# A change to a kernel

A Trainium2 kernel in raw Bass. Each change is traced through the code before it is run; then its result is given, and at the end why.

## The inputs

From the reference program:

~~~python
kernel_name = 'mk_xattn_ffn_d1_seqx_r2_d8b2bf'
~~~

The reference program's inputs, by name, type and shape:

~~~text
x: float32 [8, 512, 512]
ctx_1024: float32 [8, 512, 512]
L0_xattn_Wq: float32 [512, 512]
L0_xattn_bq: float32 [512]
L0_xattn_Wk: float32 [512, 512]
L0_xattn_bk: float32 [512]
L0_xattn_Wv: float32 [512, 512]
L0_xattn_bv: float32 [512]
L0_xattn_Wo: float32 [512, 512]
L0_xattn_bo: float32 [512]
L0_ffn_w1: float32 [2048, 512]
L0_ffn_b1: float32 [2048]
L0_ffn_w2: float32 [512, 2048]
L0_ffn_b2: float32 [512]
~~~

## The kernel

This version passes the check below. Parts that the changes do not touch are left out, as marked.

~~~python
import math
from contextlib import ExitStack
import concourse.bass as bass
from concourse import mybir
ALU = mybir.AluOpType
ACT = mybir.ActivationFunctionType
AX = mybir.AxisListType
F32, F32R, BF16 = mybir.dt.float32, mybir.dt.float32r, mybir.dt.bfloat16
I32, U8, I8 = mybir.dt.int32, mybir.dt.uint8, mybir.dt.int8
BYTES = {F32: 4, F32R: 4, I32: 4, BF16: 2, U8: 1, I8: 1}
P = 128
HALF = 64
# ... lines 13 to 17 left out
class Count:
    def __init__(self, sem):
        self.sem, self.before, self.inside, self.turns = sem, 0, 0, 0
    def loop(self, i, first, each):
        self.each, self.first = each, first
        self.before, self.inside, self.turns = self.before + self.inside - first * each, 0, i * each
    def end(self, trips):
        assert self.inside == self.each, (self.inside, self.each)
        self.before, self.inside, self.turns = self.before + self.each * (self.first + trips), 0, 0
    def link(self, eng, instruction):
        instruction.then_inc(self.sem, 1)
        self.inside += 1
        eng.wait_ge(self.sem, self.turns + (self.before + self.inside))
def build(nc, x, ctx_in, wq, bq, wk, bk, wv, bv, wo, bo, w1, b1, w2, b2, out):
    B, S, D = x.shape
    F = w1.shape[0]
    DK = D // HEADS
    KT = D // P
    HG = P // DK
    TT = S // P
    FT = F // P
    NT = B * TT
# ... lines 40 to 48 stand in the diff
    fill_back = {1: [("O", 1)], 2: [("O", 2)], 3: [("O", 3)]}
    fill_first = {0: [("v", 3), ("k", 1)], 1: [("q", 1)], 2: [("v", 2)], 3: [("K", 2)]}
    small_first = {13: [("Wo", 0), ("Wo", 1)], 14: [("Wo", 2), ("Wo", 3)]}
    fill_next = {7: [("V", 0)], 8: [("V", 1)], 9: [("V", 2)], 10: [("V", 3)], 11: [("K", 0)], 12: [("K", 1)],
                 13: [("Q", 0)], 14: [("Q", 1)]}
    fill_small = {5 + t: [("C", t)] for t in range(TT)} | {9 + t: [("X", t)] for t in range(TT)}
# ... lines 55 to 70 left out
    def batch_uses(b):
        return [use for u in range(UN) for use in small_uses(b, u) + main_uses(b, u)]
    def is_back(u, use):
        return use in fill_back.get(u, [])
# ... lines 75 to 81 stand in the diff
                 + [(B, use) for use in ends])
    ring_number = {pair: i for i, pair in enumerate(ring_uses)}
    assert len(ring_number) == len(ring_uses)
    def count(uses, kinds):
        return len([use for use in uses if use[0][0] in kinds])
    def number(kinds, b, use):
        return len([1 for _, (kind, _) in ring_uses[:ring_number[b, use]] if kind[0] in kinds])
    BEFORE_GROUPS = count(before_loop, GROUPS)
    BEFORE_OTHERS = count(before_loop, OTHERS)
    ALL_OTHERS = len([1 for _, (kind, _) in ring_uses if kind[0] in OTHERS])
    def ring_place(b, use):
        return (ring_number[b, use] - len(before_loop)) % RING
    with ExitStack() as stack:
        def sem(name):
            return stack.enter_context(nc.semaphore(name))
        start = (nc.sbuf_base + 31) // 32 * 32
        at = [start]
        def sb(name, shape, dt, where=None):
            size = (math.prod(shape[1:]) * BYTES[dt] + 31) // 32 * 32
            here = at[0] if where is None else where
            if where is None:
                at[0] += size
            return nc.alloc_sbuf_tensor_at(name, shape, dt, offset=here)
        ident = sb("ident", [P, P], F32)
# ... lines 106 to 108 left out
        bq_c, bq_s, bk_c = (sb(n, [P, KT], F32) for n in ("bq_c", "bq_s", "bk_c"))
# ... lines 110 to 116 left out
        W, WT_at = {}, {}
        for n in "qkvo":
            WT_at[n] = at[0]
            W[n] = [sb(f"W{n}T_{part}", [P, KT, D], F32R) for part in ("hi", "lo")]
        xT_at = at[0]
        xT = [sb(f"xT_{part}", [P, KT, S], F32R) for part in ("hi", "lo")]
        cT = [sb(f"cT_{part}", [P, KT, S], F32R) for part in ("hi", "lo")]
# ... lines 124 to 127 left out
        vN = sb("v", [P, 2, TT, D], F32)
        probs = sb("probs", [P, 4, HG, P], F32)
        pT = sb("pT", [P, 3, HG * P], F32)
        attn_at = at[0]
        aT = [sb(f"aT_{part}", [P, KT, S], F32R) for part in ("hi", "lo")]
# ... lines 133 to 138 left out
        neg_max = sb("neg_max", [P, 4, HG], F32)
        row_sum = sb("row_sum", [P, 4, HG], F32)
        recip = sb("recip", [P, 4, HG], F32)
        stats6 = sb("stats6", [P, TT, 6], F32)
        mean_var = sb("mean_var", [P, TT, 2], F32)
        rs_v = sb("rs_v", [P, TT], F32)
        rs_y = sb("rs_y", [P, TT], I32)
        rs_t = sb("rs_t", [P, TT], F32)
        rs_mh = sb("rs_mh", [P, TT], F32)
# ... lines 148 to 211 left out
        W2_FREE = kept_places.index(x_nat_at + 2 * D * 4) // STAYS
# ... lines 213 to 215 left out
        x1_res = sb("x1_res", [P, 2, TT, D], F32, spare_at)
        ORDER = [B - 1] + list(range(B - 1))
        banks = stack.enter_context(nc.psum_tensor("banks", [P, 8, 512], F32))
        score_bank = [banks[:, h, :] for h in range(HG)]
# ... lines 220 to 226 stand in the diff
            return (banks_67 + banks_45)[number] if number < TT else banks_67[number % 2]
        def sum_bank(k, t):
            return banks[:, k % 2 * TT + t, :]
        LAST_TILES = 5
        W2_PARTS, W2_AHEAD = KT * FT // 4, 4
        h_dram = nc.dram_tensor("h_groups", (B - 1, FT // 4, P, max(GROUP), S), F32, kind="Internal").ap()
        x1_dram = nc.dram_tensor("x1_rows", (NT, P, D), F32, kind="Internal").ap()
        w_in = {n: sem(f"w_in_{n}") for n in "qkvo"}
        small_in = sem("small_in")
        bv_in, bo_in = sem("bv_in"), sem("bo_in")
        x_in = sem("x_in")
        c_in = sem("c_in")
        res_in = [sem(f"res_in{t}") for t in range(TT)]
        x1_out = [sem(f"x1_out{t}") for t in range(TT)]
        ident_zero = sem("ident_zero")
# ... lines 242 to 252 stand in the diff
        band_ready = sem("band_ready")
        max_ready = sem("max_ready")
        exps_ready = sem("exps_ready")
        recip_ready = sem("recip_ready")
# ... lines 257 to 273 left out
        x1_res_in = [[sem(f"x1_res_in{i}_{t}") for t in range(TT)] for i in range(2)]
# ... lines 275 to 290 left out
        h_back = [[sem(f"h_back{g}_{q}") for q in range(QT)] for g in range(2)]
# ... lines 292 to 302 left out
        def _(sp):
            def load_wrapping(dst, b, signal):
                sp.dma_start(dst[0:HALF], x_rows(b, S - HALF, HALF)).then_inc(signal, 16)
                sp.dma_start(dst[HALF:P], x_rows(b, 0, HALF)).then_inc(signal, 16)
            def x_rows(b, first, n):
                return x[bass.ds(b, 1), first:first + n, :].rearrange("b r d -> (b r) d")
            def c_rows(b, t):
                return ctx_in[bass.ds(b, 1), t * P:(t + 1) * P, :].rearrange("b r d -> (b r) d")
            def load_x(b):
                load_wrapping(x_nat[:, 0, :], b, x_in)
                sp.dma_start(x_nat[:, 1:TT, :],
                             x[bass.ds(b, 1), HALF:S - HALF, :].rearrange("b (t p) d -> p (b t) d", p=P)
                             ).then_inc(x_in, 16)
# ... lines 316 to 322 left out
                    sp.dma_start(res[:, t, :], x_rows(b, t * P - HALF, P)).then_inc(res_in[t], 16)
            def store_x1(b, t):
                sp.wait_ge(x1_ready, b * TT + (t + 1))
# ... lines 326 to 337 stand in the diff
            sp.dma_start(bo_row[:, :], bo.partition_broadcast(P)).then_inc(bo_in, 16)
            for t in range(TT):
                load_res(0, t)
# ... lines 341 to 350 left out
            def batch(b, first, last):
                if b < KT:
                    load_w2_rows(b)
                if not first:
# ... lines 355 to 365 left out
                if last:
# ... lines 367 to 369 left out
                    sp.wait_ge(work_ready, number(ALL, b, ("Q", KT - 1)) + 1)
                    sp.dma_start(w2_nat[:, :, :], w2.rearrange("(m p) f -> p m f", p=P)).then_inc(w2_in, 16)
                elif b + 2 < B:
                    sp.wait_ge(work_ready, number(ALL, b, ("X", TT - 1)) + 1)
                    load_x(b + 2)
                    load_c(b + 2)
            sp.wait_ge(work_ready, before_loop.index(("X", TT - 1)) + 1)
            load_x(1)
# ... lines 378 to 382 left out
            with nc.allow_non_contiguous_dma(reason="2560 biases, once"):
# ... lines 384 to 433 left out
        def _(pool):
            own = Count(pool_own)
            pool.memset(three_halves[:, :], 1.5)
            pool.memset(ident[:, :], 0.0).then_inc(ident_zero, 1)
            pool.wait_ge(ident_zero, 1)
            own.link(pool, pool.affine_select(out=ident[:, :], in_=ident[:, :], compare_op=ALU.not_equal, fill=1.0,
                                              base=0, pattern=[[-1, P]], channel_multiplier=1))
            pool.tensor_copy(ident_b[:, :], ident[:, :]).then_inc(ident_ready, 1)
            own.link(pool, pool.memset(below[:, :], 1.0))
            own.link(pool, pool.affine_select(out=below[:, :], in_=below[:, :], compare_op=ALU.is_gt, fill=0.0,
                                              base=0, pattern=[[-1, P]], channel_multiplier=1))
            own.link(pool, pool.memset(outside[:, :], 1.0))
            own.link(pool, pool.affine_select(out=outside[0:HALF, :], in_=outside[0:HALF, :], compare_op=ALU.is_gt,
                                              fill=0.0, base=0, pattern=[[-1, P]], channel_multiplier=1))
            own.link(pool, pool.affine_select(out=outside[HALF:P, :], in_=outside[HALF:P, :], compare_op=ALU.is_ge,
                                              fill=0.0, base=-HALF, pattern=[[1, P]], channel_multiplier=-1))
            own.link(pool, pool.memset(sides_T[:, :, :], 1.0))
            own.link(pool, pool.affine_select(out=sides_T[:, 0, :], in_=sides_T[:, 0, :], compare_op=ALU.is_ge,
                                              fill=0.0, base=0, pattern=[[-1, P]], channel_multiplier=1))
            own.link(pool, pool.affine_select(out=sides_T[:, 1, :], in_=sides_T[:, 1, :], compare_op=ALU.is_gt,
                                              fill=0.0, base=0, pattern=[[1, P]], channel_multiplier=-1))
            pool.memset(far[:, :], FAR).then_inc(masks_ready, 1)
# ... lines 456 to 474 stand in the diff
                                                  mean_var[:, t, 0:1].to_broadcast([P, D]), ALU.subtract))
                pool.tensor_tensor(x_nat[:, t, :], x_nat[:, t, :], y[:, t:t + 1].to_broadcast([P, D]), ALU.mult
                                   ).then_inc(x_normed, 1)
            def second_side(b, u):
                pool.wait_ge(pT_ready, b * UN + (u + 1))
                pool.tensor_tensor(pT[:, 2, :].rearrange("p (h q) -> p h q", h=HG),
                                   pT[:, 0, :].rearrange("p (h q) -> p h q", h=HG),
                                   sides_T[:, 1, :].unsqueeze(1).to_broadcast([P, HG, P]), ALU.mult).then_inc(pT_second, 1)
            def normalise(b, u):
# ... lines 484 to 486 left out
                pool.tensor_tensor(probs[:, r, :, :], probs[:, r, :, :],
                                   recip[:, r, :].unsqueeze(2).to_broadcast([P, HG, P]), ALU.mult
                                   ).then_inc(probs_ready, 1)
            def batch(b, first, last):
                for u in range(UN):
# ... lines 492 to 495 left out
                    elif not last:
# ... lines 497 to 499 left out
                    if not last:
                        if u in (5, 6):
                            newton(b + 1, u - 5)
                        if 7 <= u < 7 + TT:
# ... lines 504 to 511 stand in the diff
            for b in range(1, B - 1):
                batch(b, False, False)
            batch(B - 1, False, True)
# ... lines 515 to 524 left out
        def _(pe):
            def three(bank, lhs, rhs, steps, ready, wait_for_last=None):
                n = 0
                for s in steps:
                    if wait_for_last is not None and s == steps[-1]:
                        wait_for_last()
                    (lh, ll), (rh, rl) = lhs(s), rhs(s)
                    for a, c in ((lh, rh), (lh, rl), (ll, rh)):
                        mm = pe.matmul(bank, a, c, start=(n == 0), stop=(n == 3 * len(steps) - 1))
                        n += 1
                mm.then_inc(ready, 1)
            def pair(two, *index):
                return tuple(part[index] for part in two)
# ... lines 538 to 540 left out
            def emptied(i):
                b, use = ring_uses[i]
                kinds, signal = ((GROUPS, groups_done) if use[0] in GROUPS else ("T", w1_placed) if use[0] == "T"
                                 else (OTHERS, work_done))
# ... lines 545 to 555 stand in the diff
                        tr = pe.transpose(bank[:, cut(m)], w_nat[kind[1]][:, m, cut(i)], ident[:, :])
                    tr.then_inc(work_ready, 1)
                elif kind in "CX":
                    if kind == "X":
                        pe.wait_ge(x_normed, b * TT + (i + 1))
                    else:
                        pe.wait_ge(c_in, b * 16 + 16)
                    for k in range(KT):
                        src = c_nat[:, i, cut(k)] if kind == "C" else x_nat[:, i, cut(k)]
                        tr = pe.transpose(bank[:, cut(k)], src, ident[:, :])
                    tr.then_inc(work_ready, 1)
# ... lines 567 to 577 stand in the diff
                    pe.wait_ge(w1_bf16, i + 1)
                    for k in range(KT):
                        tr = pe.transpose(bank.bitcast(BF16)[:, cut(k)], w1_b[:, cut(k)], ident_b[:, :])
                    tr.then_inc(w1_turned, 1)
                else:
                    three(bank, lambda c: pair(aT, every, c, cut(i)),
                          lambda c: pair(W["o"], every, c, every), range(KT), work_ready,
                          lambda: pe.wait_ge(attn_lo, b * UN + (UN - TT + i + 1)))
            def scores(b, p):
                c, j = divmod(2 * p, TT)
                if j == 0:
                    if c >= 2:
                        pe.wait_ge(groups_done, number(GROUPS, b, ("Q", c)) + 1)
                    elif b == 0 and c == 1:
                        pe.wait_ge(groups_done, number(GROUPS, b, ("q", c)) + 1)
                    elif b == 0:
                        pe.wait_ge(groups_done, BEFORE_GROUPS)
                    else:
                        pe.wait_ge(groups_done, number(GROUPS, b - 1, ("Q", c)) + 1)
                if not (isinstance(b, int) and b == 0 and p == 0):
                    pe.wait_ge(exps_ready, b * UN // 2 + p)
                for n in range(2):
                    for h in range(HG):
# ... lines 601 to 610 left out
            def turn_probs(b, u):
                pe.wait_ge(probs_ready, b * UN + (u + 1))
                if not (isinstance(b, int) and b == 0 and u == 0):
                    pe.wait_ge(pT_first, b * UN + u)
                for h in range(HG):
                    tr = pe.transpose(turn_bank[:, cut(h)], probs[:, u % 4, h, :], ident[:, :])
                tr.then_inc(turned_ready, 1)
            def values(b, u, parity):
                c, j = divmod(u, TT)
                if isinstance(b, int) and b == 0:
                    if u in (0, 2):
                        pe.wait_ge(work_done, number(OTHERS, 0, ("v", 3 - u // 2)) + 1)
                elif u == 0:
                    pe.wait_ge(work_done, number(OTHERS, b - 1, ("V", TT - 1)) + 1)
                if not (isinstance(b, int) and b == 0 and u == 0):
                    pe.wait_ge(attn_lo, b * UN + u)
                for i, t, signal in ((0, (j - 1) % TT, pT_first), (1, j, pT_second)):
                    pe.wait_ge(signal, b * UN + (u + 1))
                    for h in range(HG):
                        first = c * P + h * DK
                        mm = pe.matmul(value_bank[h * DK:(h + 1) * DK, :], vN[:, parity, t, first:first + DK],
                                       pT[:, 1 + i, cut(h)], start=(i == 0), stop=(i == 1), tile_position=(0, h * DK))
                mm.then_inc(values_ready, 1)
            def turn_tile(src, place, bank, number, widened, turned):
                pe.wait_ge(widened, number + 1)
                for k in range(4):
                    tr = pe.transpose(bank.bitcast(BF16)[:, cut(k)], src[:, place, cut(k)], ident_b[:, :])
# ... lines 638 to 644 left out
                    pe.wait_ge(w2_placed, number - 1)
                turn_tile(wb, number % 2, banks_45[number % 2], number, w2_bf16, w2_turned)
            def idle_products(n, bank, rows=W["o"][0]):
                for _ in range(n):
# ... lines 649 to 663 stand in the diff
                def fill_work(u, use):
                    i = ring_number[b, use]
                    if i >= len(before_loop) + RING:
                        emptied(i - RING)
                    shift = -1 if is_back(u, use) else 1 if is_next(u, use) else 0
                    work(use, work_bank[ring_place(b, use)], b + shift,
                         (parity + shift) % 2, (lambda uses: None) if use[0] == "v" else seen)
                for u in range(UN):
                    if u % 2 == 0:
                        if u + 2 < UN:
# ... lines 674 to 679 stand in the diff
                        emptied(n - RING)
                        idle_products(6, work_bank[(n - len(before_loop)) % RING])
                    for use in small_uses(b, u) + main_uses(b, u):
                        fill_work(u, use)
# ... lines 684 to 688 left out
            for use in ends:
                emptied(ring_number[B, use] - RING)
                work(use, work_bank[ring_place(B, use)], B - 1, 1, None)
            for n in range(W2_AHEAD):
                turn_w2(n)
                idle_products(4 if n < W2_AHEAD - 1 else 14, banks[:, 0, :])
            pe.wait_ge(work_done, ALL_OTHERS)
            pe.wait_ge(w2_placed, W2_AHEAD)
            pe.wait_ge(w1_placed, FT)
            for t in range(TT):
                turn_x(t)
                if t % 2 == 1:
                    idle_products(3, banks[:, 0, :], w1T)
            def first_product(n):
                pe.wait_ge(x_placed, n * TT + TT)
                for f in range(FT):
                    if n * FT + f >= 4:
                        pe.wait_ge(acc1_taken, n * FT + (f - 3))
                    for k in range(KT):
                        mm = pe.matmul(banks[:, f % 4, :], w1T[:, k, cut(f)], xqT[:, k, cut(n % 2, S)],
# ... lines 709 to 717 left out
            def turn_row(i):
                pe.wait_ge(wide_ready, i + 1)
                for m in range(KT):
                    tr = pe.transpose(banks[:, 4 + i, cut(m)], wide[:, m, :], ident[:, :])
                tr.then_inc(row_turned, 1)
            turn_row(0)
            idle_products(14, banks[:, 6, :], w2T)
# ... lines 725 to 746 left out
        def _(act):
            def hi_part(dst, src, bias=None, scale=1.0):
                return act.activation(dst, src, ACT.Identity, bias=0.0 if bias is None else bias, scale=scale)
            def place_of(use, two):
                kind, i = use
                return {"X": xT, "C": cT}[kind][two][:, :, i * P:(i + 1) * P]
            def take_hi(use, ready, bank):
# ... lines 754 to 760 stand in the diff
                kind, i = use
                group, bias = (k_group, bk_c) if kind in "Kk" else (q_group, bq_s)
# ... lines 763 to 769 stand in the diff
                for h in heads:
                    act.wait_ge(max_ready, b * UN * HG // 2 + (p * HG + h + 1))
                    for n in range(2):
                        r = (2 * p + n) % 4
                        last = act.activation(probs[:, r, h, :], score_bank[h][:, n * 2 * P:n * 2 * P + P], ACT.Exp,
                                              scale=-1.0, bias=neg_max[:, r, h:h + 1], accum_out=row_sum[:, r, h:h + 1])
                if heads[-1] == HG - 1:
                    last.then_inc(exps_ready, 1)
            def take_turned(b, u):
                if not (isinstance(b, int) and b == 0 and u == 0):
                    act.wait_ge(values_ready, b * UN + u)
                act.wait_ge(turned_ready, b * UN + (u + 1))
                act.copy(pT[:, 0, :], turn_bank).then_inc(pT_ready, 1)
            def attn_high(b, u):
                c, j = divmod(u, TT)
                act.wait_ge(values_ready, b * UN + (u + 1))
                hi_part(aT[0][:, c, j * P:(j + 1) * P], value_bank).then_inc(attn_hi, 1)
            def to_bf16(dst, src, number, ring, rounded, widened, turned):
# ... lines 788 to 790 left out
                act.copy(dst[:, number % ring, :], src[:, number % ring, :]).then_inc(widened, 1)
            def w1_widen(n):
# ... lines 793 to 795 left out
                act.copy(w1_b[:, :], w1_8[:, :]).then_inc(w1_bf16, 1)
            def w1_place(n, bank):
                act.wait_ge(w1_turned, n + 1)
                act.copy(w1T[:, :, n * P:(n + 1) * P],
                         bank.bitcast(BF16)[:, 0:4 * P].rearrange("p (k n) -> p k n", k=4)).then_inc(w1_placed, 1)
            def x_place(i, t):
                act.wait_ge(x_turned, i * TT + (t + 1))
# ... lines 803 to 819 stand in the diff
                    for use in small_uses(b, u):
                        take_hi(use, number(ALL, b, use), work_bank[ring_place(b, use)])
                    after = (b, u // 2 + 1) if u + 2 < UN else None if last else (b + 1, 0)
                    if after:
                        exps(*after, HALVES[u % 2])
                    for use in main_uses(b, u):
                        if use[0] in GROUPS:
                            c = use[1] + (KT if is_next(u, use) else 0)
                            take_group(use, number(ALL, b, use), work_bank[ring_place(b, use)],
# ... lines 829 to 838 left out
            own = Count(act_own)
            act.wait_ge(w2_in, 16)
            act.wait_ge(w2_steps, 1)
            def w2_round(n):
                m, g = divmod(n, FT // 4)
                own.link(act, act.activation(w8[:, n % 2, :], w2_nat[:, m, g * 512:(g + 1) * 512], ACT.Identity,
                                             scale=inv_w2[:, m:m + 1]))
                if n >= 2:
                    act.wait_ge(w2_turned, n - 1)
                act.copy(wb[:, n % 2, :], w8[:, n % 2, :]).then_inc(w2_bf16, 1)
            def w2_place(n):
                m, g = divmod(n, FT // 4)
                act.wait_ge(w2_turned, n + 1)
                act.copy(w2T[:, 4 * g:4 * g + 4, m * P:(m + 1) * P],
# ... lines 853 to 863 left out
            def first_pass(n):
                for t in range(TT):
                    part = W2_AHEAD + n * FT // 4 + t
                    if n < B - 1:
                        to_bf16(xqb, xq8, n * TT + (TT + t), TT, x_int8, x_bf16, x_turned)
                    if part < W2_PARTS:
                        w2_round(part)
                    if n < B - 1:
                        x_place(n + 1, t)
                    if part < W2_PARTS:
                        w2_place(part)
# ... lines 875 to 877 left out
            def hidden(k):
                for f in range(FT):
# ... lines 880 to 883 left out
                    elif k == 0:
# ... lines 885 to 891 left out
                    act.activation(h8[:, f % 4, :], tile, ACT.Relu, bias=h_bias[:, f:f + 1],
                                   scale=h_scale[:, f:f + 1]).then_inc(h8_ready, 1)
# ... lines 894 to 896 left out
        def _(dve):
            own = Count(dve_own)
            def link(instruction):
                own.link(dve, instruction)
            def carry_waits(site):
                dve.memset(spare[:, site:site + 1], 0.0)
            def as_f32(ap):
                return ap.bitcast(F32)
            def lo_part(dst, src, hi, bias=None):
                if bias is None:
                    return dve.tensor_tensor(dst, src, as_f32(hi), ALU.subtract)
                return dve.scalar_tensor_tensor(out=dst, in0=src, scalar=bias, in1=as_f32(hi),
                                                op0=ALU.add, op1=ALU.subtract)
            def root_guess(v, y, mh):
                dve.tensor_scalar(y, v.bitcast(I32), -0.5, 1597463007.0, ALU.mult, ALU.add)
                return dve.tensor_scalar(mh, v, -0.5, None, ALU.mult)
            def inverse_root(v, y, mh, t):
                link(root_guess(v, y, mh))
                yf = y.bitcast(F32)
                for _ in range(4):
                    link(dve.tensor_tensor(t, yf, yf, ALU.mult))
                    link(dve.tensor_tensor(t, t, mh, ALU.mult))
                    link(dve.scalar_tensor_tensor(out=yf, in0=t, scalar=1.5, in1=yf, op0=ALU.add, op1=ALU.mult))
            def x_stats(b, t):
                if t == 0:
                    dve.wait_ge(x_in, b * 48 + 48)
                last = dve.bn_stats(stats6[:, t, :], x_nat[:, t, :])
                if t < TT - 1:
                    return
                if not (isinstance(b, int) and b == 0):
                    dve.wait_ge(x_normed, b * TT)
                link(last)
                carry_waits(0)
                for t in range(TT):
# ... lines 931 to 948 stand in the diff
                    cols = slice(i * P, (i + 1) * P)
                    lo_part(two[1][:, :, cols], bank.rearrange("p (k n) -> p k n", k=KT), two[0][:, :, cols]
                            ).then_inc(work_done, 1)
                elif kind in "Vv":
                    dve.tensor_tensor(vN[:, parity, i, :], bank, bv_row[:, :], ALU.add).then_inc(work_done, 1)
                else:
                    dve.wait_ge(res_biased, b * TT + (i + 1))
                    carry_waits(1 + UN + 2 * i)
                    tile = res[:, i, :]
                    dve.tensor_tensor_reduce(tile, bank, tile, 1.0, -LARGE, ALU.add, ALU.max,
                                             res_max[:, i:i + 1]).then_inc(work_done, 1)
            def row_stats(i, done):
                dve.wait_ge(work_done, done + 1)
# ... lines 962 to 964 left out
            def band(b, p, heads):
                j, r = 2 * p % TT, 2 * p % 4
                if heads[0] == 0:
                    dve.wait_ge(scores_ready, b * UN // 2 + (p + 1))
                carry_waits(1 + 2 * p + (heads[0] > 0))
                for h in heads:
                    four = score_bank[h].rearrange("p (n i k) -> p n i k", n=2, i=2)
                    last = dve.copy_predicated(four[:, :, 0, :], below[:, :].bitcast(I32).unsqueeze(1).to_broadcast([P, 2, P]),
                                               four[:, :, 1, :])
                    if j != 0:
                        last.then_inc(band_ready, 1)
                if j == 0:
                    link(last)
                    carry_waits(0)
                    for h in heads:
                        dve.copy_predicated(score_bank[h][:, 0:P], outside[:, :].bitcast(I32),
                                            far[:, :].to_broadcast([P, P])).then_inc(band_ready, 1)
                for h in heads:
                    dve.wait_ge(band_ready, b * UN * HG // 2 + (p * HG + h + 1))
                    four = score_bank[h].rearrange("p (n i k) -> p n i k", n=2, i=2)
                    dve.tensor_reduce(neg_max[:, r:r + 2, h], four[:, :, 0, :], AX.X, ALU.min).then_inc(max_ready, 1)
# ... lines 986 to 989 left out
            def first_side(b, u):
                dve.wait_ge(pT_ready, b * UN + (u + 1))
                dve.tensor_tensor(pT[:, 1, :].rearrange("p (h q) -> p h q", h=HG),
                                  turn_bank.rearrange("p (h q) -> p h q", h=HG),
                                  sides_T[:, 0, :].unsqueeze(1).to_broadcast([P, HG, P]), ALU.mult).then_inc(pT_first, 1)
# ... lines 995 to 999 left out
            def w2_half(m, i):
                dve.wait_ge(w2_rows_in, 16 * (m + 1))
                dve.tensor_reduce(am2_halves[:, m, i:i + 1], w2_rows[:, i * (F // 2):(i + 1) * (F // 2)], AX.X, ALU.max,
                                  apply_absolute_value=True).then_inc(w2_halves, 1)
            def w2_scales():
                dve.wait_ge(w2_halves, 2 * KT)
                link(dve.tensor_reduce(am2[:, :], am2_halves[:, :, :], AX.X, ALU.max))
                link(dve.tensor_scalar(s_w2[:, :], am2[:, :], Q_EPS, 1.0 / 127.0, ALU.max, ALU.mult))
                dve.reciprocal(inv_w2[:, :], s_w2[:, :]).then_inc(w2_steps, 1)
            def w1_stats(n):
                two = slice(n, n + 2)
                dve.wait_ge(w1_in, 16 * (n // 4 + 1))
                link(dve.tensor_reduce(am1[:, two], w1_nat[:, n % 4:n % 4 + 2, :], AX.X, ALU.max, apply_absolute_value=True))
                link(dve.tensor_scalar(s_w1[:, two], am1[:, two], Q_EPS, 1.0 / 127.0, ALU.max, ALU.mult))
                link(dve.reciprocal(inv_w1[:, two], s_w1[:, two]))
            def w1_round(n):
                if n > 0:
# ... lines 1017 to 1041 stand in the diff
                link(dve.tensor_copy(x1_mean_var[:, bass.ds(b * TT, TT), :], res_mv[:, :, :]))
            stats_slots = {0: [0], 2: [1], 5: [2], 6: [3]}
            def batch(b, parity, first, last):
                def take_from(u, use):
                    shift = -1 if is_back(u, use) else 1 if is_next(u, use) else 0
                    take(use, number(SPLIT, b, use), number(ALL, b, use), work_bank[ring_place(b, use)],
                         b + shift, (parity + shift) % 2)
                for u in range(UN):
                    after = ((b, u // 2 + 1) if u + 2 < UN else None if last else (b + 1, 0))
                    if after:
                        band(*after, HALVES[u % 2])
                    if u > 0:
                        attn_low(b, u - 1)
                    elif not first:
# ... lines 1056 to 1061 left out
                    if u in (0, 4) and not last:
                        x_stats(b + 1, u // 2)
                        x_stats(b + 1, u // 2 + 1)
                    for use in main_uses(b, u):
                        if use[0] in OTHERS:
                            take_from(u, use)
                    if not first:
                        for i in stats_slots.get(u, ()):
                            row_stats(i, number(OTHERS, b if i else b - 1, ("O", i)))
                    if last and u in (UN - 2, UN - 1):
                        row_stats(u - (UN - 2), number(OTHERS, b, ("o", u - (UN - 2))))
# ... lines 1073 to 1080 left out
                    if u == 12 and not first:
# ... lines 1082 to 1087 left out
            row_stats(TT - 2, number(OTHERS, B - 1, ("o", TT - 2)))
            for use in ends:
                take(use, None, number(ALL, B, use), work_bank[ring_place(B, use)], B - 1, 1)
                row_stats(use[1], number(OTHERS, B, use))
            keep_stats(B - 1)
            link(dve.tensor_scalar(n_v[:, :], x1_mean_var[:, :, 1], LN_EPS, None, ALU.add))
            inverse_root(n_v[:, :], n_y[:, :], n_a[:, :], n_t[:, :])
            n_r = n_y[:, :].bitcast(F32)
            link(dve.tensor_tensor(n_t[:, :], x1_max[:, :], x1_mean_var[:, :, 0], ALU.subtract))
            link(dve.tensor_tensor(n_t[:, :], n_t[:, :], n_r, ALU.mult))
            dve.tensor_reduce(g_xmax, n_t[:, :], AX.X, ALU.max).then_inc(xmax_ready, 1)
            dve.wait_ge(xmax_all, 1)
            link(dve.tensor_scalar(s_in, g_xall, Q_EPS, 1.0 / 255.0, ALU.max, ALU.mult))
            link(dve.reciprocal(inv_in, s_in))
            link(dve.tensor_scalar(n_a[:, :], n_r, inv_in, None, ALU.mult))
            def x_round(i, t):
# ... lines 1104 to 1106 left out
                col = i * TT + t
                dve.tensor_scalar(xq8[:, t, :], x1_in[:, t, :], x1_mean_var[:, bass.ds(col, 1), 0],
                                  n_a[:, bass.ds(col, 1)], ALU.subtract, ALU.mult).then_inc(x_int8, 1)
# ... lines 1110 to 1115 left out
            def first_product(n):
                for f in range(FT):
# ... lines 1118 to 1121 left out
                    if i < stay:
# ... lines 1123 to 1126 left out
                        elif n == W2_FREE and f == 0:
# ... lines 1128 to 1165 left out
            dve.tensor_reduce(g_hmax, acc_top[:, :], AX.X, ALU.max).then_inc(hmax_ready, 1)
# ... lines 1167 to 1170 left out
            dve.tensor_scalar(h_bias[:, :], b1q[:, :], inv_h, None, ALU.mult).then_inc(h_steps, 1)
# ... lines 1172 to 1176 left out
            def scale_row():
                dve.tensor_scalar(scale2_row[:, :], banks[:, 4, :], s_h, None, ALU.mult).then_inc(rows_ready, 1)
            def b2_to_row():
                dve.wait_ge(row_turned, 2)
                dve.tensor_copy(b2_row[:, :], banks[:, 5, :]).then_inc(rows_ready, 1)
# ... lines 1182 to 1186 left out
            def scaled(k, t):
# ... lines 1188 to 1193 left out
                dve.tensor_tensor(y_out[:, t, :], sum_bank(k, t), scale2_row[:, :], ALU.mult).then_inc(scaled_ready, 1)
# ... lines 1195 to 1243 left out
~~~

## The check

Each version is built for the chip and then run in the instruction-level simulator with its race detector on. The run must end, and the outputs must be finite and agree with the reference within bounds. A version can fail by a data race, a semaphore race, a deadlock, NaN or inf, wrong values, a read of memory that it has not written, or a refusal by the build. The simulator fills memory that was never written with NaN and refuses most reads of bytes that still belong to an earlier tile. The race detector takes semaphore waits and drains, with what follows from them, as order. Queue order serves between TensorE's matmuls and transposes, except in the row-tile case below; on another engine it does not order a compute instruction's write after an earlier compute instruction's read, whatever the distance. It also counts as data races, when nothing orders them, two engines on one PSUM bank and 32-partition quadrant, reads included; two matmuls from different row tiles of one tiling mode into one bank and quadrant; and two Pool instructions in which different Q7 cores both read or both write the same 16 partitions, the cores being counted from each operand's start partition. A wait on an engine's compute instruction covers its earlier compute instructions. Most reads of SBUF or PSUM bytes last written under another tensor's name are refused, padding included.

## Change 1, to the kernel above

~~~diff
--- before.py
+++ after.py
@@ -40,9 +40,10 @@
     UN = KT * TT
     SCALE = 1.0 / math.sqrt(DK)
     assert (S, D, HG, TT) == (512, 512, 4, 4)
-    before_loop = ([("Wk", k) for k in range(KT)] + [("C", t) for t in range(TT)] + [("K", 0)]
-                   + [("Wq", k) for k in range(KT)] + [("X", t) for t in range(TT)] + [("Q", 0)]
-                   + [("Wv", k) for k in range(KT)] + [("V", 0), ("V", 1)])
+    before_loop = ([("Wk", k) for k in range(KT)] + [("C", t) for t in range(TT)] + [("Gq", k) for k in range(KT)]
+                   + [("K", 0)] + [("X", t) for t in range(TT)] + [("Gv", k) for k in range(KT)] + [("Q", 0)]
+                   + [("V", 0), ("V", 1)])
+    early_banks = [0, 1, 2, 3, 6, 7, 4, 5, 0, 1, 2, 3, 6, 7, 4, 5, 0, 1, 2, 3, 6, 7, 4, 5]
     fill = {0: [("K", 2)], 4: [("K", 3)], 5: [("Q", 2)], 6: [("Q", 3)], UN - 1: [("O", 0)]}
     fill_last = {0: [("K", 2)], 5: [("Q", 2)], 8: [("K", 3)], 9: [("Q", 3)],
                  13: [("o", 0)], 14: [("o", 1)], 15: [("o", 2)]}
@@ -75,7 +76,7 @@
     def is_next(u, use):
         return use in fill_next.get(u, []) + fill_small.get(u, [])
     ends = [("o", TT - 1)]
-    ALL, SPLIT, GROUPS, OTHERS = "WCXKQkqVvOo", "WCX", "KQkq", "WCXVvOo"
+    ALL, SPLIT, GROUPS, OTHERS = "WGCXKQkqVvOo", "WCX", "KQkq", "WCXVvOo"
     RING = 2
     HALVES = (range(HG // 2), range(HG // 2, HG))
     ring_uses = ([(None, use) for use in before_loop] + [(b, use) for b in range(B) for use in batch_uses(b)]
@@ -220,7 +221,8 @@
         turn_bank = banks[:, 4, :]
         value_bank = banks[:, 5, 0:P]
         work_bank = [banks[:, i, :] for i in (6, 7)]
-        early_bank = [banks[:, i, :] for i in (6, 7, 4, 5)]
+        def early_bank(n):
+            return banks[:, early_banks[n], :]
         banks_67 = [banks[:, i, :] for i in (6, 7)]
         banks_45 = [banks[:, i, :] for i in (4, 5)]
         def x_bank(number):
@@ -242,11 +244,11 @@
         ident_ready = sem("ident_ready")
         masks_ready = sem("masks_ready")
         x_vars = sem("x_vars")
-        roots_ready = sem("roots_ready")
         x_normed = sem("x_normed")
         work_ready = sem("work_ready")
         work_hi = sem("work_hi")
         work_done = sem("work_done")
+        g_copied, g_low = sem("g_copied"), sem("g_low")
         groups_done = sem("groups_done")
         bq_scaled = sem("bq_scaled")
         scores_ready = sem("scores_ready")
@@ -326,12 +328,9 @@
                 sp.dma_start(x1_dram[bass.ds(b * TT + t, 1), :, :].rearrange("n p d -> p (n d)"),
                              res[:, t, :]).then_inc(x1_out[t], 16)
             sp.dma_start(w_nat["k"][:, :, :], wk.rearrange("(m p) d -> p m d", p=P)).then_inc(w_in["k"], 16)
+            load_x(0)
             load_c(0)
-            load_x(0)
             sp.dma_start(w_nat["q"][:, :, :], wq.rearrange("(m p) d -> p m d", p=P)).then_inc(w_in["q"], 16)
-            with nc.allow_non_contiguous_dma(reason="512 biases, once"):
-                for col, vec in ((bq_c, bq), (bk_c, bk)):
-                    sp.dma_start(col[:, :], vec.rearrange("(c p) -> p c", p=P)).then_inc(small_in, 16)
             sp.dma_start(w_nat["v"][:, :, :], wv.rearrange("(m p) d -> p m d", p=P)).then_inc(w_in["v"], 16)
             sp.dma_start(bv_row[:, :], bv.partition_broadcast(P)).then_inc(bv_in, 16)
             sp.dma_start(w_nat["o"][:, :, :], wo.rearrange("(m p) d -> p m d", p=P)).then_inc(w_in["o"], 16)
@@ -456,19 +455,15 @@
             def add_bias(b, t):
                 pool.wait_ge(res_in[t], b * 32 + 32 if t == 0 else b * 16 + 16)
                 pool.tensor_tensor(res[:, t, :], res[:, t, :], bo_row[:, :], ALU.add).then_inc(res_biased, 1)
-            def newton(b, part, ready=None):
+            def newton(b, part):
                 y, t = rs_y[:, :].bitcast(F32), rs_t[:, :]
                 if part == 0:
-                    pool.wait_ge(x_vars, b + 1)
+                    pool.wait_ge(x_vars, b)
                 for n in range(2):
                     own.link(pool, pool.tensor_tensor(t, y, y, ALU.mult))
                     own.link(pool, pool.tensor_tensor(t, t, rs_mh[:, :], ALU.mult))
                     own.link(pool, pool.tensor_tensor(t, t, three_halves[:, :], ALU.add))
-                    last = pool.tensor_tensor(y, y, t, ALU.mult)
-                    if ready is None or n == 0:
-                        own.link(pool, last)
-                    else:
-                        last.then_inc(ready, 1)
+                    own.link(pool, pool.tensor_tensor(y, y, t, ALU.mult))
             def x_norm(t):
                 y = rs_y[:, :].bitcast(F32)
                 own.link(pool, pool.tensor_tensor(x_nat[:, t, :], x_nat[:, t, :],
@@ -504,8 +499,13 @@
                             x_norm(u - 7)
                     if UN - TT <= u:
                         add_bias(b, u - (UN - TT))
-            newton(0, 0)
-            newton(0, 1, roots_ready)
+            def g_lows(n, k):
+                pool.wait_ge(g_copied, "qv".index(n) * KT + (k + 1))
+                hi, lo = (part[:, k, :] for part in W[n])
+                pool.tensor_tensor(lo, vN[:, 1, k, :], hi.bitcast(F32), ALU.subtract).then_inc(g_low, 1)
+            for n in "qv":
+                for k in range(KT):
+                    g_lows(n, k)
             normalise(0, 0)
             pool.wait_ge(bo_in, 16)
             batch(0, True, False)
@@ -545,11 +545,12 @@
                 pe.wait_ge(signal, number(kinds, b, use) + 1)
             def emptied_early(n):
                 use = before_loop[n]
-                kinds, signal = (GROUPS, groups_done) if use[0] in GROUPS else (OTHERS, work_done)
+                kinds, signal = ((GROUPS, groups_done) if use[0] in GROUPS else ("G", g_copied) if use[0][0] == "G"
+                                 else (OTHERS, work_done))
                 pe.wait_ge(signal, count(before_loop[:n], kinds) + 1)
             def work(use, bank, b, parity, seen):
                 kind, i = use
-                if kind[0] == "W":
+                if kind[0] in "WG":
                     if i == 0:
                         pe.wait_ge(w_in[kind[1]], 16)
                     for m in range(KT):
@@ -567,11 +568,14 @@
                 elif kind in GROUPS:
                     src = cT if kind in "Kk" else xT
                     if i == 0:
-                        seen([("C" if kind == "K" else "X", TT - 1), ("W" + kind.lower(), KT - 1)])
+                        seen([("C" if kind == "K" else "X", TT - 1)])
+                        if kind == "Q":
+                            pe.wait_ge(g_low, KT)
                     three(bank, lambda k: pair(W[kind.lower()], every, k, cut(i)),
                           lambda k: pair(src, every, k, every), range(KT), work_ready)
                 elif kind in "Vv":
-                    seen([("C", i), ("Wv", KT - 1)])
+                    seen([("C", i)])
+                    pe.wait_ge(g_low, 2 * KT)
                     three(bank, lambda k: pair(cT, every, k, cut(i)),
                           lambda k: pair(W["v"], every, k, every), range(KT), work_ready)
                 elif kind == "T":
@@ -649,15 +653,23 @@
                     pe.matmul(bank, rows[:, 0, 0:P], rows[:, 1, 0:512], start=True, stop=True)
             def seen_before(uses):
                 pe.wait_ge(work_done, max(count(before_loop[:before_loop.index(v)], OTHERS) for v in uses) + 1)
+            def idle_turns(n, bank):
+                for _ in range(n):
+                    pe.matmul(bank, ident[:, :], ident[:, :], start=True, stop=True)
             pe.wait_ge(ident_ready, 1)
+            idle_turns(12, banks[:, 5, 0:P])
             for n, use in enumerate(before_loop):
-                if n >= 4:
-                    emptied_early(n - 4)
-                work(use, early_bank[n % 4], 0, 0, seen_before)
-                if use == ("Wv", KT - 1):
+                if use == ("C", 0):
+                    idle_turns(10, banks[:, 5, 0:P])
+                if n >= 8:
+                    emptied_early(n - 8)
+                if use == ("Gq", 0):
+                    idle_turns(3, early_bank(n)[:, 0:P])
+                work(use, early_bank(n), 0, 0, seen_before)
+                if use == ("Q", 0):
+                    pe.wait_ge(work_done, count(before_loop[:before_loop.index(("V", 0))], OTHERS))
+                    pe.wait_ge(g_copied, 2 * KT)
                     scores(0, 0)
-            pe.wait_ge(work_done, BEFORE_OTHERS)
-            pe.wait_ge(groups_done, BEFORE_GROUPS)
             def batch(b, parity, first, last):
                 def seen(uses):
                     pe.wait_ge(work_done, number(OTHERS, b, uses[0]) + 1)
@@ -674,6 +686,8 @@
                             scores(b, u // 2 + 1)
                         elif not last:
                             scores(b + 1, 0)
+                    if first and u == 0:
+                        pe.wait_ge(work_done, BEFORE_OTHERS)
                     turn_probs(b, u)
                     if last and not main_uses(b, u):
                         n = min(ring_number[b, use] for v in range(u, UN) for use in main_uses(b, v))
@@ -754,7 +768,12 @@
                 kind, i = use
                 act.wait_ge(work_ready, ready + 1)
                 if kind[0] == "W":
-                    hi_part(W[kind[1]][0][:, i, :], bank, scale=-SCALE if kind == "Wq" else 1.0).then_inc(work_hi, 1)
+                    hi_part(W[kind[1]][0][:, i, :], bank).then_inc(work_hi, 1)
+                elif kind[0] == "G":
+                    hi_part(W[kind[1]][0][:, i, :], bank)
+                    if kind[1] == "v":
+                        act.wait_ge(g_low, i + 1)
+                    act.copy(vN[:, 1, i, :], bank).then_inc(g_copied, 1)
                 else:
                     hi_part(place_of(use, 0), bank.rearrange("p (k n) -> p k n", k=KT)).then_inc(work_hi, 1)
             def take_group(use, ready, bank, scores_done=None):
@@ -763,7 +782,8 @@
                 act.wait_ge(work_ready, ready + 1)
                 if scores_done is not None and scores_done > 0:
                     act.wait_ge(scores_ready, scores_done)
-                act.activation(group[:, i % 2, :], bank, ACT.Identity, bias=bias[:, i:i + 1]).then_inc(groups_done, 1)
+                act.activation(group[:, i % 2, :], bank, ACT.Identity, bias=bias[:, i:i + 1],
+                               scale=1.0 if kind in "Kk" else -SCALE).then_inc(groups_done, 1)
             def exps(b, p, heads):
                 if heads[0] == 0 and not (isinstance(b, int) and b == 0 and p < 2):
                     act.wait_ge(turned_ready, b * UN + (2 * p - 2))
@@ -803,17 +823,21 @@
                 act.copy(xqT[:, :, i % 2 * S + t * P:i % 2 * S + (t + 1) * P],
                          x_bank(i * TT + t).bitcast(BF16)[:, 0:4 * P].rearrange("p (k n) -> p k n", k=4)
                          ).then_inc(x_placed, 1)
+            with nc.allow_non_contiguous_dma(reason="512 biases, once"):
+                for col, vec in ((bk_c, bk), (bq_c, bq)):
+                    act.dma_start(col[:, :], vec.rearrange("(c p) -> p c", p=P)).then_inc(small_in, 16)
             for n, use in enumerate(before_loop):
                 if use == ("K", 0):
                     act.wait_ge(small_in, 32)
                 if use == ("Q", 0):
                     act.wait_ge(bq_scaled, 1)
-                if use[0][0] in SPLIT:
-                    take_hi(use, n, early_bank[n % 4])
+                if use[0][0] in SPLIT + "G":
+                    take_hi(use, n, early_bank(n))
                 elif use[0] in GROUPS:
-                    take_group(use, n, early_bank[n % 4])
+                    take_group(use, n, early_bank(n))
                 if use == ("V", 0):
-                    exps(0, 0, range(HG))
+                    for heads in HALVES:
+                        exps(0, 0, heads)
             def batch(b, first, last):
                 for u in range(UN):
                     take_turned(b, u)
@@ -931,18 +955,15 @@
                     last = dve.bn_aggr(mean_var[:, t, :], stats6[:, t, :])
                 link(last)
                 link(dve.tensor_scalar(rs_v[:, :], mean_var[:, :, 1], LN_EPS, None, ALU.add))
-                root_guess(rs_v[:, :], rs_y[:, :], rs_mh[:, :]).then_inc(x_vars, 1)
+                if not (isinstance(b, int) and b == 0):
+                    root_guess(rs_v[:, :], rs_y[:, :], rs_mh[:, :]).then_inc(x_vars, 1)
             def take(use, number_hi, ready, bank, b, parity):
                 kind, i = use
                 if kind[0] in SPLIT:
                     dve.wait_ge(work_hi, number_hi + 1)
                 else:
                     dve.wait_ge(work_ready, ready + 1)
-                if kind == "Wq":
-                    hi = W["q"][0][:, i, :]
-                    dve.scalar_tensor_tensor(out=W["q"][1][:, i, :], in0=bank, scalar=-SCALE, in1=as_f32(hi),
-                                             op0=ALU.mult, op1=ALU.subtract).then_inc(work_done, 1)
-                elif kind[0] == "W":
+                if kind[0] == "W":
                     lo_part(W[kind[1]][1][:, i, :], bank, W[kind[1]][0][:, i, :]).then_inc(work_done, 1)
                 elif kind in "CX":
                     two = {"X": xT, "C": cT}[kind]
@@ -1017,25 +1038,26 @@
                     dve.wait_ge(w1_bf16, n)
                 dve.tensor_scalar(w1_8[:, :], w1_nat[:, n % 4, :], inv_w1[:, n:n + 1], None, ALU.mult).then_inc(w1_int8, 1)
             for n, use in enumerate(before_loop):
-                if use == ("K", 0):
+                if use == ("C", 0):
                     for t in range(TT):
                         x_stats(0, t)
-                if use == ("X", 0):
-                    dve.wait_ge(roots_ready, 1)
+                if use == ("K", 0):
+                    inverse_root(rs_v[:, :], rs_y[:, :], rs_mh[:, :], rs_t[:, :])
                     for t in range(TT):
                         dve.tensor_scalar(x_nat[:, t, :], x_nat[:, t, :], mean_var[:, t, 0:1],
                                           rs_y[:, t:t + 1].bitcast(F32), ALU.subtract, ALU.mult).then_inc(x_normed, 1)
-                if use == ("Wq", KT - 1):
+                if use == ("X", 0):
                     dve.wait_ge(small_in, 32)
                     dve.tensor_scalar(bq_s[:, :], bq_c[:, :], -SCALE, None, ALU.mult).then_inc(bq_scaled, 1)
                 if use == ("V", 0):
                     dve.wait_ge(masks_ready, 1)
-                    band(0, 0, range(HG))
+                    for heads in HALVES:
+                        band(0, 0, heads)
                     dve.wait_ge(bv_in, 16)
-                if use[0] not in GROUPS:
-                    take(use, count(before_loop[:n], SPLIT), n, early_bank[n % 4], 0, 0)
                 if use == ("V", 1):
                     reciprocal(0, 0)
+                if use[0] not in GROUPS and use[0][0] != "G":
+                    take(use, count(before_loop[:n], SPLIT), n, early_bank(n), 0, 0)
             def keep_stats(b):
                 dve.wait_ge(x1_ready, b * TT + TT)
                 dve.tensor_copy(x1_max[:, bass.ds(b * TT, TT)], res_max[:, :])
~~~

### Trace

1. Hunks in order.
 - `before_loop`: now 0-3 Wk, 4-7 C, 8-11 Gq, 12 K0, 13-16 X, 17-20 Gv, 21 Q0, 22-23 V0, V1. The length is 24, as before. `early_banks` is 0,1,2,3,6,7,4,5 three times.
 - `ALL` gains "G". `early_bank` becomes a function.
 - Semaphores: `roots_ready` goes; `g_copied` and `g_low` come.
 - SP: x is loaded before c, and the two bias loads leave.
 - Pool: `newton` waits `x_vars >= b`; batch 0's newton is replaced by `g_lows`, which uses `vN[:, 1, k, :]`.
 - PE: `emptied_early` handles G, `work` takes "WG", new waits on `g_low`, idle matmuls into banks 5 and 0, scores after Q0, the `BEFORE_OTHERS` wait moves into `batch`, and the `BEFORE_GROUPS` wait after the loop goes.
 - ACT: a G branch, `-SCALE` moved into `take_group`, bias DMAs, exps in halves.
 - DVE: batch 0's root is made on DVE, Wq's scaled low part leaves, band runs in halves, and `reciprocal(0, 0)` runs before V1's take.

2. Kind tests. "Gq" and "Gv" are two-letter strings. `"Gq" in "KQkq"` and `"Gv" in "Vv"` are both false as substrings. PE catches them first with `kind[0] in "WG"`, and the transpose reads `w_nat[kind[1]]`. Each G increments `work_ready` once, and ACT waits `ready + 1` with ready = n. With "G" in `ALL`, `number(ALL, ...)` still counts these. "G" is in none of SPLIT, GROUPS or OTHERS, and G increments none of `work_hi`, `groups_done`, `work_done`. The counts agree.

3. Early bank reuse. Use n shares its bank with n-8.
 - n=8 (bank 0): `emptied_early(0)` waits `work_done >= 1`, Wk0's low part. The three idle matmuls into bank 0 come after that wait.
 - n=12 (bank 6): C0, `work_done >= 5`.
 - n=16 (bank 0): Gq0, `g_copied >= 1`. That increment sits on the `act.copy`, after `hi_part` on ACT, so both ACT reads are covered.
 - n=20 (bank 6): K0, `groups_done >= 1`. n=21 (bank 7): X0, `work_done >= 9`. n=22 (bank 4): X1, 10. n=23 (bank 5): X2, 11.
 Idle matmuls into bank 5 occur before n=7 uses it, and only TensorE is there. All are full 128-row products, so no row-tile clash arises.

4. Do scores(0, 0) overwrite banks 0-3 too early? Their last users are X3 (0), Gv0 (1), Gv1 (2), Gv2 (3). PE waits `work_done >= 12`, which is W4+C4+X4, hence X3, and `g_copied >= 8`. Inside, p=0 waits `groups_done >= 2`, so K0 and Q0 are both stored. Closed.

5. Entering the batches. `fill_work` omits `emptied` for ring uses 24 and 25, in banks 6 and 7. Bank 6 last held Gv3, covered by `g_copied >= 8`; bank 7 last held Q0, covered by `groups_done >= 2`. Banks 4 and 5 held V0 and V1. `turn_probs(0, 0)` follows the new `pe.wait_ge(work_done, BEFORE_OTHERS)`, 14, so both have been read. scores(0, 1), which can run before that, writes only banks 0-3 after `exps_ready >= 1`.

6. The scratch in vN. Gq copies k=0..3 into `vN[:, 1, k, :]`, and Pool waits `g_copied >= k+1`. Pool reads the copy and `hi`, which ACT wrote just before the copy, then increments `g_low`. Could Gv_i overwrite it while Pool reads? ACT executes `act.wait_ge(g_low, i + 1)` first, which is Pool's q step i. The later V writes of parity 1 come in batch 0's u=7..10. DVE writes them after PE's `work_ready`, and PE waited `g_low >= 8` for V0. Batch 0's "v" fills use parity 0. The tensor is the same one, `vN`, throughout, and Pool touches SBUF only, so its no-PSUM rule (the Trainium skill, GPSIMD reference) is kept. Any placement of another tensor over vN is in lines left out; vN itself is allocated with no `where`.

7. Operands for the products. Q0 waits `seen` X3 (`work_done >= 12`) and `g_low >= 4`; the high parts follow through `g_copied`. V0 waits C0 and `g_low >= 8`. K0 drops its Wk wait, but `seen` for C3 gives `work_done >= 8`, above Wk3's 4. Later batches see larger values.

8. Scale. Formerly Wq held -SCALE. Now `take_group` computes `-SCALE * bank + bq_s`, with bq_s = -SCALE*bq. The Trainium skill's ScalarE page gives `func(scale * in + bias)`, so the value is the same up to rounding. K keeps scale 1.0. DVE drops its Wq branch, and no printed use of Wq remains scaled.

9. Roots for batch 0. `x_stats(0, 3)` links the bn_aggr and the rs_v write. At K0, `inverse_root` links the guess and every Newton step, so the `x_nat` update reads a finished rs_y and mean_var. The same waits cover the bn_stats reads before x_nat is overwritten. For batch 1, `x_stats` waits `x_normed >= 4`, covering DVE's reads of mean_var and rs_y. Its root_guess makes `x_vars` 1, and Pool's `newton(1, 0)` waits 1. Batch B-1 waits B-1, again its own increment. Closed.

10. Bias DMAs. ACT issues two, 16 each, and both consumers wait the full 32. The Trainium skill's DMA page allows plain copies from ACT. Whether SP's later 2560-bias loads share `small_in` is in lines left out; the printed increments total 32.

11. Halves. `band` in halves increments `max_ready` for heads 0..3 in order, and ACT waits h+1. `exps_ready` rises only when `heads[-1] == 3`, once. ACT reads a head's bank after DVE's last instruction on it, and DVE is then on other banks. Sites 1 and 2 of `carry_waits` are the ones later batches use for p=0.

12. Deadlock. ACT at Gv0 needs Pool's q step, which needs Gq only. PE at X needs DVE's roots, which need C lows and x_in. DVE's band needs scores, which need X lows, Q0 on ACT, bq_scaled (before X0 on DVE) and all G copies. Pool's mask work precedes its lows and depends on nothing later. `reciprocal(0, 0)` before V1's take needs exps, which do not need V1; PE's scores(0, 1) does not need V1's take either. PE then waits 14 while DVE can go on. No cycle appears. SP's `before_loop.index(("X", 3)) + 1` gives 17 and still marks x_nat as free.

13. Weighing. No printed step leads to a fault. The riskiest new access is the reuse of `vN[:, 1, k, :]` by two weights and then by V. It is closed by `act.wait_ge(g_low, i + 1)` and PE's `pe.wait_ge(g_low, 2 * KT)`. The remaining doubt lies in lines left out (placement, `small_in`). The forecast is a pass.

Verdict before the run: it passes the check (chance of passing: 83 in 100).

### Result

The version passed the check. It also gave the right result on a Trainium2 chip.

## Why change 1 passed

A near version failed with a data race:

~~~text
PsumBankConflict: PSUM bank conflict (core 0): DVE READ(banks) and the earlier PE WRITE(banks) both use PSUM bank 6, partitions 0-31, and nothing orders them: the earlier instruction is PE instruction #185 and engine DVE is only synchronized with PE instructions through #173.
Prior Instruction I-1822 :  PE Matmult out=[dt.float32@banks_set+3072:[[4096, 128], [1, 512]]] in=[dt.float32r@WvT_hi_66_set+1536:[[2048, 128], [1, 512]], dt.float32r@cT_lo_73_set+1920:[[2048, 128], [1, 128]]] start_tensor_calc=False stop_tensor_calc=True tile_size=(128, 128) tile_position=(0, 0)  update:S[work_ready]++1
[cut]
~~~

From that version to this one:

~~~diff
--- before.py
+++ after.py
@@ -77,5 +77,5 @@
         return use in fill_next.get(u, []) + fill_small.get(u, [])
     ends = [("o", TT - 1)]
-    ALL, SPLIT, GROUPS, OTHERS = "WCXKQkqVvOo", "WCX", "KQkq", "WCXVvOo"
+    ALL, SPLIT, GROUPS, OTHERS = "WGCXKQkqVvOo", "WCX", "KQkq", "WCXVvOo"
     RING = 2
     HALVES = (range(HG // 2), range(HG // 2, HG))
~~~

The place that could most easily break is the count behind every batch-time `work_ready` wait. Each of the eight G uses ends in `tr.then_inc(work_ready, 1)`, so the 24 uses of `before_loop` raise it to 24. Inside a batch the target is `number(ALL, b, use) + 1`. With "G" in `ALL`, the first ring use after them gets 24 + 1 = 25, which PE reaches only when that product is complete.

The near version leaves "G" out of `ALL`, so the same target is 16 + 1 = 17, which is already met. Its message names a PE write to bank 6 with `WvT_hi` and `cT_lo` offset 1920 = 3*512 + 3*128, that is k = 3, tile 3. It carries `work_ready` ++1. This is likely ("v", 3), the `fill_first[0]` use, in `work_bank[0]`. The DVE read is likely the `tensor_tensor` of `take`, let through by `dve.wait_ge(work_ready, ready + 1)`.

The deciding rule is the check's, shown in the message: two engines on one PSUM bank and quadrant need an order. The Trainium skill's PSUM page makes the same collision a hardware error on trn2. The near version has not been run on a chip; the passing version gave the right result there.

The trace in hindsight. The forecast was right. Step 2 decided it: it noted that each G use increments `work_ready` once and that `number(ALL, ...)` counts them, which is exactly the line that the near version lacks. Recounted, 4 + 4 + 4 + 1 + 4 + 4 + 1 + 2 = 24 uses, `BEFORE_OTHERS` = 14, and the bank reuse waits 1, 5, 9, 10, 11 all hold. Step 13 ranked the `vN` scratch as riskiest; that access is indeed closed by `act.wait_ge(g_low, i + 1)` and PE's `pe.wait_ge(g_low, 2 * KT)`. Steps 6 and 10 left placement over `vN` and other users of `small_in` to unprinted lines; the pass settles both for the simulator, and the chip result was right too.

To carry over. When new uses increment a shared counter semaphore, check that every formula that computes wait targets on it, including kind strings such as `ALL` used by later batches, counts them; a low target passes early and lets a reader into a PSUM bank that PE is still writing.
